# A change to a kernel

A Trainium2 kernel in raw Bass. Each change is traced through the code before it is run; then its result is given, and at the end why.

## The inputs

The reference program's inputs, by name, type and shape:

~~~text
x: float32 [16, 512, 128]
adj: float32 [512, 512]
L0_gnn_alpha_train: float32 [512]
L0_gnn_w: float32 [128, 128]
L0_gnn_d: float32 [128]
L0_gnn_fc_in_w: float32 [128, 128]
L0_gnn_fc_in_b: float32 [128]
L1_gnn_W1: float32 [128, 128]
L1_gnn_b1: float32 [128]
L1_gnn_W2: float32 [128, 128]
L1_gnn_b2: float32 [128]
~~~

## The kernel

This version passes the check below. Parts that the changes do not touch are left out, as marked.

~~~python
import math
import numpy as np
import concourse.bass as bass
from concourse import mybir
from contextlib import ExitStack
F32 = mybir.dt.float32
ALU = mybir.AluOpType
ACT = mybir.ActivationFunctionType
AX = mybir.AxisListType
P = 128
N = 512
T = N // P
# ... lines 13 to 15 left out
STEPS = 8
BINOMIAL = [[math.comb(n, i) for i in range(STEPS + 1)] for n in range(STEPS + 1)]
DT = 1.0 / STEPS
LEAF = 16
# ... lines 20 to 29 left out
PANEL = 16
# ... lines 31 to 57 left out
class Chain:
    def __init__(self, eng, sem):
        self.eng, self.sem, self.n = eng, sem, 0
# ... lines 61 to 63 left out
    def post(self, ins):
        ins.then_inc(self.sem, 1)
        self.n += 1
    def sync(self):
        self.eng.wait_ge(self.sem, self.n)
    def mark(self, ins):
        self.post(ins)
        return self.n
    def wait(self, number):
        self.eng.wait_ge(self.sem, number)
    def restart(self):
        self.sync()
        self.eng.sem_clear(self.sem)
        self.n = 0
# ... lines 78 to 82 left out
def eig_gnn(nc, x, adj, alpha, w, d, fcw, fcb, W1, b1, W2, b2, consts, out, stop=99):
    ctx = ExitStack()
    with ctx:
        def sb(name, shape):
            return ctx.enter_context(nc.sbuf_tensor(name, shape, F32))
        def sem(name):
            return ctx.enter_context(nc.semaphore(name))
        ps = [ctx.enter_context(nc.psum_tensor(f"ps{i}", [P, N], F32)) for i in range(8)]
        ident = sb("ident", [P, P + 1])
        iota = sb("iota", [P, N])
        G = sb("G", [P, STEPS, P])
# ... lines 94 to 98 left out
        lower = sb("lower", [P, P])
        before = sb("before", [P, T, N])
        notafter = sb("notafter", [P, T, N])
        ones = sb("ones", [P, P])
# ... lines 103 to 106 left out
        dcol = sb("dcol", [P, 1])
# ... lines 108 to 117 left out
        cI = sb("cI", [P, P])
        sparks = sb("sparks", [P, P])
        swap = sb("swap", [2 * PANEL, 2 * PANEL])
        A = sb("A", [P, T, N])
        AsT = sb("AsT", [P, T, N])
        UR = sb("UR", [P, 2 * T * N])
# ... lines 124 to 129 stand in the diff
        erow = sb("erow", [P, N + 2])
        am = sb("am", [P, N + 8])
        qrow = sb("qrow", [P, N])
        small = sb("small", [P, 64])
        NL = N // LEAF
# ... lines 135 to 155 left out
        c4 = sb("c4", [P, 16, T])
        tables_loaded = sem("tables_loaded")
        adj_loaded = sem("adj_loaded")
        weights_loaded = sem("weights_loaded")
# ... lines 160 to 165 left out
        adj_transposed = sem("adj_transposed")
        degrees_ready = sem("degrees_ready")
        degree_roots_ready = sem("degree_roots_ready")
        inverse_roots_ready = sem("inverse_roots_ready")
        inverse_roots_row_ready = sem("inverse_roots_row_ready")
# ... lines 171 to 181 stand in the diff
        y_ready = sem("y_ready")
        cy_ready = sem("cy_ready")
        z_ready = sem("z_ready")
        s_ready = sem("s_ready")
        panel_ready = sem("panel_ready")
        panel_copied = sem("panel_copied")
        panel_added = sem("panel_added")
# ... lines 189 to 192 left out
        householder_chain = sem("householder_chain")
# ... lines 194 to 220 left out
        gate_ready = sem("gate_ready")
        scaled_adj_ready = sem("scaled_adj_ready")
        leaf_vectors_ready = sem("leaf_vectors_ready")
        constants_ready = sem("constants_ready")
        euler_ready = sem("euler_ready")
        euler_stored = sem("euler_stored")
        powers_ready = sem("powers_ready")
        offsets_ready = sem("offsets_ready")
        offsets_scaled = sem("offsets_scaled")
        terms_ready = sem("terms_ready")
# ... lines 231 to 305 left out
        def while_leaves_left(eng, more, ready, sweep, after=None):
# ... lines 307 to 309 left out
            with eng.Fori(0, CHUNKS):
                eng.reg_load(left, more[0:1, 0:1].bitcast(mybir.dt.int32))
                with eng.If_ne(left, 0):
                    with eng.Fori(0, SWEEPS):
                        sweep()
                    if after:
# ... lines 316 to 325 stand in the diff
        mats = [A, Vt]
        def tiles_on(k):
            return slice((k + 1) // P, T)
        def window_of(k):
            tp = (k + 1) // P
            return tp, T - tp, (k + 1) % P
        def panels():
            for kb in range(PANEL, N - 1, PANEL):
                tp, n_on, pp = window_of(kb)
                if kb + 3 + n_on < N - 1:
                    yield kb, tp, n_on
        first_pair, current = [0] * N, [0] * N
        for i, (kb, tp, n_on) in enumerate(panels()):
            for k in range(kb + 3 + n_on, N):
                first_pair[k], current[k] = kb, (i + 1) % 2
        panel_at = {kb: (i, tp, n_on) for i, (kb, tp, n_on) in enumerate(panels())}
        def panel_stage(k):
            kb = k - k % PANEL
            if kb in panel_at and k - kb < 3 + panel_at[kb][2]:
                return (kb, k - kb) + panel_at[kb]
            return None
# ... lines 347 to 353 stand in the diff
        ones_chain = h[:, 2, 3 * N:3 * N + 36].rearrange("p (t v) -> p t v", t=T)
        offset_cols, binomials, offsets = (h[:, 2, 3 * N + 40 + 12 * i:3 * N + 49 + 12 * i] for i in range(3))
        offset_rows = h[0:STEPS + 1, 2, 3 * N + P:3 * N + 2 * P]
        ones_rows = h[0:STEPS + 1, 3, 3 * N:4 * N]
        offset_field = sib[:, 0:T, :]
        terms = [G[:, i, :] for i in range(STEPS)] + [fcwT[:, :]]
# ... lines 360 to 366 left out
        def _(sp):
            sp.dma_start(m1[:, :, :], adj.rearrange("(j p) n -> p j n", p=P)).then_inc(adj_loaded, 16)
            sp.dma_start(ident[:, :], consts["c_ident"]).then_inc(tables_loaded, 16)
            sp.dma_start(lower[:, :], consts["c_lower"]).then_inc(tables_loaded, 16)
            sp.dma_start(al4[:, :], alpha.rearrange("(j p) -> p j", p=P), allow_slow_non_contiguous=True).then_inc(alpha_loaded, 16)
            for dst, src in ((dcol, d), (b1col, b1), (fcbcol, fcb)):
                sp.dma_start(dst[:, :], src.rearrange("(p o) -> p o", o=1)).then_inc(weights_loaded, 16)
            sp.dma_start(b2_r[:, :], b2.partition_broadcast(P)).then_inc(weights_loaded, 16)
            for dst, src in ((wmat, w), (fcw_s, fcw), (W1s, W1), (W2s, W2)):
                sp.dma_start(dst[:, :], src).then_inc(weights_loaded, 16)
# ... lines 377 to 411 left out
        def _(pe):
# ... lines 413 to 432 left out
            def euler():
# ... lines 434 to 515 left out
                for grp in range(4):
                    cols = slice(grp * N, (grp + 1) * N)
                    for i in range(4):
# ... lines 519 to 527 left out
                        for mat in (Mt, M2t):
                            pe.wait_ge(euler_stored, n - 1)
# ... lines 530 to 537 left out
                    for third in (2, 1, 0):
                        for m in range(T):
                            pe.wait_ge(euler_stored, n if m == 0 else n - 1)
# ... lines 541 to 548 left out
                            for i in range(4):
                                for r in range(STEP3):
                                    last = nc.tensor.matmul(ps[6 + n % 2][:, tile(i)], Zt[r][i][:, tile(m)], terms[STEP3 * third + r],
                                                            start=(third == 2 and r == 0), stop=(r == STEP3 - 1 and (third == 2 or i == 3)))
                                if i < 3:
                                    yield
# ... lines 555 to 560 stand in the diff
                tp, n_on, pp = window_of(k)
                first, npend = first_pair[k], k - first_pair[k]
                final = k == N - 2
# ... lines 564 to 613 stand in the diff
                    if step == 0 and adds_done:
                        pe.wait_ge(panel_added, adds_done)
                    if step < 2:
                        if step == 1:
                            pe.wait_ge(panel_copied, 2 * index + 1)
# ... lines 619 to 627 stand in the diff
                        if step == 2:
                            pe.wait_ge(panel_copied, 2 * index + 2)
                        else:
                            pe.wait_ge(panel_added, adds_done)
# ... lines 632 to 639 stand in the diff
            nc.tensor.matmul(ps[0][:, 0:1], ident[:, 0:1].broadcast_to([P, P]), small[:, 40:41], start=True, stop=True)
            for j in range(T):
                at = slice(max(j * P, 1), (j + 1) * P)
                last = nc.tensor.matmul(ps[0][:, at], ones[:, :], junk[:, at], start=True, stop=True)
# ... lines 644 to 646 left out
            def count_left():
                take(pe, left_ready)
                nc.tensor.matmul(ps[0][0:1, 0:1], qs[:, 8:9], ones[0:NL, 0:1], start=True, stop=True).then_inc(left_summed, 1)
# ... lines 650 to 658 left out
            for li, b in enumerate(LEVELS):
                final = b == N
# ... lines 661 to 793 left out
        def _(pool):
            nc.gpsimd.memset(UR[:, :], 0.0).then_inc(pairs_zeroed, 1)
# ... lines 796 to 799 left out
            for j in range(STEPS + 1):
                nc.gpsimd.memset(binomials[:, j:j + 1], float(BINOMIAL[STEPS][j]))
            pool.wait_ge(tables_loaded, 16 * 2)
            ts(cI[:, :], ident[:, 0:P], (1.0 - DT) / DT, None, ALU.mult)
# ... lines 804 to 829 stand in the diff
            pool.wait_ge(tridiagonal_ready, 1)
            z(nc.gpsimd.tensor_copy(Vt[:, :, :], pairs[:, :, :, 0]))
            z.restart()
            nc.gpsimd.tensor_copy(U, Vt[:, :, :]).then_inc(vectors_packed, 1)
            cos_r, nsin_r = rots[:, 1, :], rots[:, 2, :]
            over_rows = lambda v: v.unsqueeze(1).broadcast_to([NL, LEAF, LEAF])
            def products():
                z.post(tt(zcos[:, :, :], Zr[:, :, :], over_rows(cos_r), ALU.mult))
# ... lines 838 to 856 left out
        def _(act):
            def layernorm_scalar(done):
                for j in range(T):
# ... lines 860 to 863 left out
                    nc.scalar.activation(lnv[:, 1, :], lnv[:, 0, :], ACT.Sqrt).then_inc(deviations_ready, 1)
# ... lines 865 to 868 left out
            def euler():
# ... lines 870 to 917 left out
                nc.scalar.activation(ones_rows, ps[6 + n % 2][0:STEPS + 1, :], ACT.Copy).then_inc(euler_stored, 1)
# ... lines 919 to 921 left out
                nc.scalar.activation(offset_rows, ps[6 + n % 2][0:STEPS + 1, tile(0)], ACT.Copy).then_inc(euler_stored, 1)
# ... lines 923 to 925 left out
                nc.scalar.activation(offset_field, ps[6 + n % 2][:, :].rearrange("p (t n) -> p t n", t=T), ACT.Copy).then_inc(euler_stored, 1)
                n += 1
                yield
                for grp in range(4):
                    cols = slice(grp * N, (grp + 1) * N)
                    for i in range(4):
                        for r in range(STEP3):
# ... lines 933 to 935 left out
                            nc.scalar.activation(Zt[r][i], ps[6 + n % 2][:, :], ACT.Copy).then_inc(euler_stored, 1)
                            n += 1
                            yield
                    for third in (2, 1, 0):
                        for m in range(T):
                            for _ in range(3 if third == 2 else 7):
                                yield
                            act.wait_ge(euler_ready, n + 1)
                            nc.scalar.activation(middle[:, m, :] if third == 1 else h[:, m, cols], ps[6 + n % 2][:, :],
                                                 ACT.Copy).then_inc(euler_stored, 1)
                            n += 1
# ... lines 947 to 957 stand in the diff
                    kb, step, index, t0, n0 = stage
                    if step < 2 + n0:
# ... lines 960 to 970 stand in the diff
            if stop <= 2:
                return
            def sweep():
                take(act, shift_square_ready)
                nc.scalar.activation(qs[:, 1:2], qs[:, 0:1], ACT.Sqrt).then_inc(shift_root_ready, 1)
                take(act, pair_square_ready)
                nc.scalar.activation(qs[:, 3:4], qs[:, 2:3], ACT.Sqrt).then_inc(pair_root_ready, 1)
                take(act, sweep_squares_ready)
                nc.scalar.activation(roots[:, 1, :, :], roots[:, 0, :, :], ACT.Sqrt).then_inc(sweep_roots_ready, 1)
# ... lines 980 to 986 left out
            for li, b in enumerate(LEVELS):
                act.wait_ge(z_squares_ready, li + 1)
                nc.scalar.activation(rows[9][:, 1:N + 1], rows[4][:, 1:N + 1], ACT.Sqrt).then_inc(z_roots_ready, 1)
# ... lines 990 to 995 left out
                nc.scalar.activation(lanes[:, 30, :], lanes[:, 29, :], ACT.Sqrt).then_inc(lengths_ready, 1)
# ... lines 997 to 1028 left out
        def _(dve):
# ... lines 1030 to 1072 left out
            h_ = Chain(dve, householder_chain)
            dve.wait_ge(pairs_zeroed, 1)
            dve.wait_ge(constants_ready, 1)
            h_.post(nc.vector.tensor_copy(small[:, 40:41], A[:, 0, 0:1]))
            h_.post(nc.vector.tensor_copy(column_of(0, slice(1, T), 1), A[:, 1:T, 0]))
# ... lines 1078 to 1114 stand in the diff
                    if step < 2 + n0:
                        state["panel"] += 1
                    if step >= 3:
                        j = t0 + step - 3
                        dve.wait_ge(panel_ready, state["panel"] - (1 if step < 2 + n0 else 0))
                        tt(mats[1 - current[k]][:, j, kb:N], mats[current[k]][:, j, kb:N], ps[5][:, kb:N], ALU.add).then_inc(panel_added, 1)
# ... lines 1121 to 1215 stand in the diff
                    op0=ALU.mult, op1=ALU.add).then_inc(x_ready, 1)
            for k in range(N - 1):
                if k == 2:
                    a4, na4 = c4[:, 14, :], c4[:, 15, :]
                    dve.wait_ge(gate_exp_ready, 1)
                    c(ts(a4, c4[:, 13, :], 1.0, None, ALU.add))
                    c(nc.vector.reciprocal(a4, a4))
                    c(ts(a4, a4, 0.5 * DT, None, ALU.mult))
                    ts(na4, a4, -1.0, None, ALU.mult).then_inc(gate_ready, 1)
# ... lines 1225 to 1228 left out
            for j in range(T):
                first = max(j * P, 1)
# ... lines 1231 to 1235 left out
            nc.vector.tensor_copy(NOTE, ones[:, 0:1]).then_inc(diagonal_ready, 1)
            dve.wait_ge(diagonal_row_ready, 1)
            h_(nc.vector.tensor_copy(drow[:, :], ps[0][:, :]))
            nc.vector.tensor_copy(NOTE, ones[:, 0:1]).then_inc(tridiagonal_ready, 1)
# ... lines 1240 to 1311 left out
            first = slice(0, LEAF - 1)
# ... lines 1313 to 1333 left out
            DL, _, EL, DL1, DIF, E4, _, SG1, SG2, DEN, TWO, NTWO, MR = (S1(i) for i in range(12, 25))
# ... lines 1335 to 1413 left out
            def pivots():
                for n, i in enumerate(range(LEAF - 2, -1, -1)):
                    inverse = q.mark(nc.vector.reciprocal(at(TV, i + 1), at(QV if n else AV, i + 1)))
# ... lines 1417 to 1560 left out
            for li, b in enumerate(LEVELS):
                nb = N // b
# ... lines 1563 to 1597 left out
                for j in range(T):
# ... lines 1599 to 1602 left out
                    else:
                        g.post(ts(m3[:, j, win], keyr[:, win], key4[:, j:j + 1], None, ALU.is_lt, ALU.add,
                                  accum_out=r1[:, j:j + 1]))
# ... lines 1606 to 1709 left out
                if b < P:
                    tiles = lambda r: r.rearrange("p (q t) -> p q t", t=P)
                    over = lambda m: m.unsqueeze(1).broadcast_to([P, T, P])
# ... lines 1713 to 1799 left out
                for n in range(NEWTON):
                    secular(t4, True, distances)
                    has_f = g.mark(tt(F, sum1, rho4, ALU.mult))
# ... lines 1803 to 1843 left out
                for j in range(T):
                    win = window(b, j)
                    mine = slice(j * P, (j + 1) * P)
# ... lines 1847 to 1924 left out
~~~

## The check

Each version is built for the chip and then run in the instruction-level simulator with its race detector on. The run must end, and the outputs must be finite and agree with the reference within bounds. A version can fail by a data race, a semaphore race, a deadlock, NaN or inf, wrong values, a read of memory that it has not written, or a refusal by the build. The simulator fills memory that was never written with NaN and refuses most reads of bytes that still belong to an earlier tile.

## Change 1, to the kernel above

~~~diff
--- before.py
+++ after.py
@@ -124,6 +124,7 @@
         U = UR[:, 0:T * N].rearrange("p (t n) -> p t n", t=T)
         m3 = UR[:, T * N:2 * T * N].rearrange("p (t n) -> p t n", t=T)
         pairs = UR[:, :].rearrange("p (t n s) -> p t n s", t=T, s=2)
+        flat = UR[:, :].rearrange("p (t m) -> p t m", t=T)
         m1 = sb("m1", [P, T, N])
         m2 = sb("m2", [P, T, N])
         drow = sb("drow", [P, N])
@@ -171,11 +172,18 @@
         pairs_zeroed = sem("pairs_zeroed")
         x_ready = sem("x_ready")
         row_ready = sem("row_ready")
-        square_ready = sem("square_ready")
-        norm2_ready = sem("norm2_ready")
         root_ready = sem("root_ready")
         xm_ready = sem("xm_ready")
         r_ready = sem("r_ready")
+        e_ready = sem("e_ready")
+        signs_ready = sem("signs_ready")
+        invb_ready = sem("invb_ready")
+        mb_ready = sem("mb_ready")
+        t_ready = sem("t_ready")
+        beta_ready = sem("beta_ready")
+        u1_ready = sem("u1_ready")
+        u_ready = sem("u_ready")
+        y_done = sem("y_done")
         y0_ready = sem("y0_ready")
         dots_ready = sem("dots_ready")
         pivot_row_ready = sem("pivot_row_ready")
@@ -316,10 +324,10 @@
                         after()
                     take(eng, ready)
         NOTE = small[:, 23:24]
-        S0, RN, Q, RQ, HRQ, RB, SG, GT, SGB, INVB, BETA, U1, TMP, K2, SQ, CPART, HAL, CORR1 = (small[:, i:i + 1] for i in range(18))
-        NA = small[:, 30:32]
-        N2, AL = NA[:, 0:1], NA[:, 1:2]
-        corr, y, z, ucN, tcol, y0, acorr = (c4[:, i, :] for i in range(7))
+        S0, RN, Q, RQ, HK, RB, SG, GT, GZ, INVB, NINVB, U1, TMP, P0, BETAQ, RB0, HAL = (small[:, i:i + 1] for i in range(17))
+        NA, CY = small[:, 44:49], small[:, 50:52]
+        XN, N2, AL = (NA[:, i:i + 1] for i in (2, 3, 4))
+        corr, y, z, ucN, tcol, y0, acorr, yq = (c4[:, i, :] for i in range(8))
         MB, SPART = small[:, 32:33], small[:, 33:34]
         scratch = [junk[:, :], eye[:, :, :].rearrange("p a b -> p (a b)"), leafsel[:, :], iota[:, :]]
         panel_rows = [junk_a[0:2 * PANEL, :], qrow[0:2 * PANEL, :]]
@@ -347,7 +355,7 @@
         def column_of(k, tiles, s):
             return pairs[:, tiles, k, s]
         def euler_units(k):
-            return (0, 0) if k < 8 else (1, 0) if k < 2 * P else (1, 1)
+            return 1 if 8 <= k < 3 * P - 1 else 0
         Mrow, AH = before, notafter
         Mt, M2t, M3t = AsT, m1, m2
         powers = [ident[:, 0:P]] + [h[:, (i // 4), 3 * N + (i % 4) * P:3 * N + (i % 4 + 1) * P] for i in range(STEPS)]
@@ -555,6 +563,15 @@
                             last.then_inc(euler_ready, 1)
                             n += 1
                             yield
+            def reflected_product(k):
+                tp, n_on, pp = window_of(k)
+                pe.wait_ge(z_ready, k + 1)
+                if n_on >= 2:
+                    nc.tensor.matmul(ps[1][:, 0:1], ones[:, :], SPART, start=True, stop=True).then_inc(s_ready, 1)
+                else:
+                    pe.wait_ge(u_ready, k + 1)
+                    nc.tensor.matmul(ps[1][:, 0:1], pairs[:, tp, k, 1:2].broadcast_to([P, P]), pairs[:, tp, k, 0:1],
+                                     start=True, stop=True).then_inc(s_ready, 1)
             state = euler()
             adds_done = 0
             for k in range(N - 1):
@@ -564,50 +581,35 @@
                 x_of = lambda j: pairs[:, j, k, 1:2]
                 one = ident[:, pp:pp + 1]
                 over = lambda col: col.broadcast_to([P, P])
+                def pivot_row():
+                    if npend:
+                        pe.wait_ge(r_ready, k)
+                        nc.tensor.matmul(ps[4][:, 0:2 * npend], over(one), flat[:, tp, 2 * first:2 * k],
+                                         start=True, stop=True).then_inc(pivot_row_ready, 1)
+                if n_on == 1:
+                    reflected_product(k - 1)
                 pe.wait_ge(x_ready, k + 1)
-                if n_on >= 3:
+                if n_on > 1:
                     for j in range(tp, T):
                         last = nc.tensor.transpose(ps[0][:, j * P:(j + 1) * P], over(x_of(j)), ident[:, 0:P])
                     last.then_inc(row_ready, 1)
-                if n_on >= 2:
-                    pe.wait_ge(square_ready, k + 1)
-                    nc.tensor.matmul(ps[1][:, 0:1], ones[:, :], SQ, start=True, stop=True)
-                else:
-                    nc.tensor.matmul(ps[1][:, 0:1], over(x_of(tp)), x_of(tp), start=True, stop=True)
-                nc.tensor.matmul(ps[1][:, 1:2], over(x_of(tp)), one, start=True, stop=True).then_inc(norm2_ready, 1)
-                if n_on < 3 and not final:
-                    if k and current[k] != current[k - 1]:
-                        pe.wait_ge(panel_added, adds_done)
-                    for i in range(n_on):
-                        for j in range(tp, T):
-                            last = nc.tensor.matmul(ps[3][:, i:i + 1], mats[current[k]][:, j, (tp + i) * P:(tp + i + 1) * P], x_of(j),
-                                                    start=(j == tp), stop=(j == T - 1))
-                    last.then_inc(y0_ready, 1)
+                    if k:
+                        reflected_product(k - 1)
                 pe.wait_ge(xm_ready, k + 1)
-                if k:
-                    pe.wait_ge(r_ready, k)
+                pe.wait_ge(e_ready, k + 1)
                 for j in range(tp, T):
-                    last = nc.tensor.matmul(ps[2][:, 0:2 * npend + 2].rearrange("p (l s) -> p l s", s=2), over(x_of(j)),
-                                            pairs[:, j, first:k + 1, ::-1], start=(j == tp), stop=(j == T - 1))
+                    last = nc.tensor.matmul(ps[2][:, 0:2 * npend + 3], over(x_of(j)), flat[:, j, 2 * first:2 * k + 3],
+                                            start=(j == tp), stop=(j == T - 1))
                 last.then_inc(dots_ready, 1)
-                if npend:
-                    nc.tensor.matmul(ps[4][:, 0:2 * npend].rearrange("p (l s) -> p l s", s=2), over(one),
-                                     pairs[:, tp, first:k, ::-1], start=True, stop=True).then_inc(pivot_row_ready, 1)
-                for _ in range(euler_units(k)[0]):
+                if n_on == 1:
+                    if not final:
+                        if current[k] != current[k - 1]:
+                            pe.wait_ge(panel_added, adds_done)
+                        nc.tensor.matmul(ps[3][:, 0:1], mats[current[k]][:, tp, tp * P:(tp + 1) * P], x_of(tp),
+                                         start=True, stop=True).then_inc(y0_ready, 1)
+                    pivot_row()
+                for _ in range(euler_units(k)):
                     next(state, None)
-                if final:
-                    break
-                pe.wait_ge(y_ready, k + 1)
-                if n_on >= 2:
-                    nc.tensor.matmul(ps[3][:, 8:9], ones[:, :], CPART, start=True, stop=True)
-                else:
-                    nc.tensor.matmul(ps[3][:, 8:9], over(y[:, 0:1]), x_of(tp), start=True, stop=True)
-                nc.tensor.matmul(ps[3][:, 9:10], over(y[:, 0:1]), one, start=True, stop=True).then_inc(cy_ready, 1)
-                pe.wait_ge(z_ready, k + 1)
-                if n_on >= 2:
-                    nc.tensor.matmul(ps[4][:, 0:1], ones[:, :], SPART, start=True, stop=True).then_inc(s_ready, 1)
-                else:
-                    nc.tensor.matmul(ps[4][:, 0:1], over(z[:, 0:1]), pairs[:, tp, k, 0:1], start=True, stop=True).then_inc(s_ready, 1)
                 stage = panel_stage(k)
                 if stage:
                     kb, step, index, t0, n0 = stage
@@ -619,9 +621,10 @@
                             nc.tensor.matmul(ps[5][0:2 * PANEL, kb:N], swap[:, :], panel_rows[0][:, kb:N],
                                              start=True, stop=True).then_inc(panel_ready, 1)
                         else:
+                            pe.wait_ge(r_ready, k)
                             for j in range(t0, T):
                                 last = nc.tensor.transpose(ps[5][0:2 * PANEL, j * P:(j + 1) * P],
-                                                           pairs[:, j, kb - PANEL:kb, :].rearrange("p l s -> p (l s)"), ident[:, 0:P])
+                                                           flat[:, j, 2 * (kb - PANEL):2 * kb], ident[:, 0:P])
                             last.then_inc(panel_ready, 1)
                     elif step < 2 + n0:
                         j = t0 + step - 2
@@ -632,8 +635,16 @@
                         nc.tensor.matmul(ps[5][:, kb:N], panel_rows[0][:, j * P:(j + 1) * P], panel_rows[1][:, kb:N],
                                          start=True, stop=True).then_inc(panel_ready, 1)
                         adds_done += 1
-                for _ in range(euler_units(k)[1]):
-                    next(state, None)
+                if final:
+                    break
+                if n_on > 1:
+                    pe.wait_ge(y_ready, k + 1)
+                    nc.tensor.matmul(ps[3][:, 8:10], ones[:, :], CY, start=True, stop=True).then_inc(cy_ready, 1)
+                    pivot_row()
+                else:
+                    pe.wait_ge(y_done, k + 1)
+                    nc.tensor.matmul(ps[3][:, 8:10], over(y[:, 0:1]), flat[:, tp, 2 * k + 1:2 * k + 3],
+                                     start=True, stop=True).then_inc(cy_ready, 1)
             for _ in state:
                 pass
             pe.wait_ge(diagonal_ready, 1)
@@ -804,26 +815,47 @@
             nc.gpsimd.tensor_copy(swap[:, :].rearrange("p (l s) -> p l s", s=2),
                                   ident[0:2 * PANEL, 0:2 * PANEL].rearrange("p (l s) -> p l s", s=2)[:, :, ::-1])
             ts(sparks[:, :], ident[:, 0:P], SPARK, None, ALU.mult).then_inc(constants_ready, 1)
-            pool.wait_ge(weights_loaded, 16 * 8)
-            ts(dcol[:, :], dcol[:, :], 0.0, 1.0, ALU.max, ALU.min).then_inc(constants_ready, 1)
-            pool.wait_ge(gate_ready, 1)
-            for j in range(T):
-                z.post(ts(Mrow[:, j, :], m1[:, j, :], c4[:, 14, j:j + 1], None, ALU.mult))
-            z.sync()
-            for j in range(T):
-                z.post(ts(offset_field[:, j, :], ident[:, 0:P], c4[:, 15, j:j + 1], None, ALU.mult))
-            z.sync()
-            for j in range(T):
-                mine = slice(j * P, (j + 1) * P)
-                last = tt(Mrow[:, j, mine], Mrow[:, j, mine], offset_field[:, j, :], ALU.add)
-            last.then_inc(scaled_adj_ready, 1)
-            pool.wait_ge(euler_stored, 16)
-            tt(offset_cols, offset_cols, binomials, ALU.mult).then_inc(offsets_scaled, 1)
-            for j in range(STEPS - 1, -1, -1):
-                for i in range(STEPS - j):
-                    z(ts(cI[:, :], powers[i], DT * BINOMIAL[i + j][j], None, ALU.mult))
-                    z(tt(terms[j], terms[j], cI[:, :], ALU.add))
-            nc.gpsimd.tensor_copy(small[:, 41:42], ones[:, 0:1]).then_inc(terms_ready, 1)
+            def preparations():
+                pool.wait_ge(weights_loaded, 16 * 8)
+                ts(dcol[:, :], dcol[:, :], 0.0, 1.0, ALU.max, ALU.min).then_inc(constants_ready, 1)
+                pool.wait_ge(gate_ready, 1)
+                yield
+                for j in range(T):
+                    mine = slice(j * P, (j + 1) * P)
+                    z.post(ts(Mrow[:, j, :], m1[:, j, :], c4[:, 14, j:j + 1], None, ALU.mult))
+                    z(ts(offset_field[:, j, :], ident[:, 0:P], c4[:, 15, j:j + 1], None, ALU.mult))
+                    last = tt(Mrow[:, j, mine], Mrow[:, j, mine], offset_field[:, j, :], ALU.add)
+                    if j == T - 1:
+                        last.then_inc(scaled_adj_ready, 1)
+                    yield
+                for _ in range(32):
+                    yield
+                pool.wait_ge(euler_stored, 16)
+                tt(offset_cols, offset_cols, binomials, ALU.mult).then_inc(offsets_scaled, 1)
+                for j in range(STEPS - 1, -1, -1):
+                    for i in range(STEPS - j):
+                        z(ts(cI[:, :], powers[i], DT * BINOMIAL[i + j][j], None, ALU.mult))
+                        z(tt(terms[j], terms[j], cI[:, :], ALU.add))
+                        yield
+                nc.gpsimd.tensor_copy(small[:, 41:42], ones[:, 0:1]).then_inc(terms_ready, 1)
+                yield
+            setup = preparations()
+            for k in range(N - 1):
+                pool.wait_ge(root_ready, 2 * k + 2)
+                z.post(ts(SG, AL, 0.0, 0.5, ALU.is_ge, ALU.subtract))
+                z.post(ts(GZ, XN, 0.0, 0.5, ALU.is_le, ALU.subtract))
+                ts(GT, XN, 0.0, None, ALU.is_gt)
+                z.sync()
+                tt(HAL, AL, SG, ALU.mult)
+                tt(P0, GZ, SG, ALU.mult).then_inc(signs_ready, 1)
+                if window_of(k)[1] > 1:
+                    pool.wait_ge(beta_ready, k + 1)
+                    z(tt(U1, AL, erow[:, k:k + 1], ALU.subtract))
+                    tt(U1, U1, GT, ALU.mult).then_inc(u1_ready, 1)
+                if k >= 4:
+                    next(setup, None)
+                if k % PANEL == PANEL - 1:
+                    z.restart()
             z.restart()
             if stop <= 2:
                 return
@@ -947,11 +979,54 @@
                             yield
             state = euler()
             panel_inputs = 0
+            act.wait_ge(pairs_zeroed, 1)
+            act.wait_ge(tables_loaded, 16 * 2)
+            nc.scalar.activation(flat[:, 0, 2:3], ident[:, 1:2], ACT.Copy).then_inc(e_ready, 1)
             for k in range(N - 1):
-                act.wait_ge(norm2_ready, k + 1)
-                nc.scalar.activation(S0, ps[1][:, 0:1], ACT.Sqrt).then_inc(root_ready, 1)
-                nc.scalar.activation(NA, ps[1][:, 0:2], ACT.Copy).then_inc(root_ready, 1)
-                for _ in range(euler_units(k)[0]):
+                tp, n_on, pp = window_of(k)
+                first, npend = first_pair[k], k - first_pair[k]
+                final = k == N - 2
+                below = lower[:, pp:pp + 1]
+                if n_on > 1:
+                    act.wait_ge(x_ready, k + 1)
+                    nc.scalar.activation(column_of(k, slice(tp + 1, T), 0), column_of(k, slice(tp + 1, T), 1), ACT.Copy)
+                    nc.scalar.activation(pairs[:, tp, k, 0:1], pairs[:, tp, k, 1:2], ACT.Copy, scale=below).then_inc(xm_ready, 1)
+                if not final:
+                    nt, _, npp = window_of(k + 1)
+                    nc.scalar.activation(flat[:, nt, 2 * k + 4:2 * k + 5], ident[:, npp:npp + 1], ACT.Copy).then_inc(e_ready, 1)
+                act.wait_ge(dots_ready, k + 1)
+                nc.scalar.activation(S0, ps[2][:, 2 * npend + 1:2 * npend + 2], ACT.Sqrt).then_inc(root_ready, 1)
+                if npend:
+                    nc.scalar.activation(NA, ps[2][:, 2 * npend - 2:2 * npend + 3], ACT.Copy).then_inc(root_ready, 1)
+                else:
+                    nc.scalar.activation(NA[:, 2:5], ps[2][:, 0:3], ACT.Copy).then_inc(root_ready, 1)
+                if k and window_of(k - 1)[0] != tp:
+                    nc.scalar.activation(pairs[:, tp - 1, k, 0:1], ident[:, 0:1], ACT.Copy, scale=0.0)
+                if not final:
+                    after = (k + 2) % P
+                    act.wait_ge(invb_ready, k + 1)
+                    if n_on > 1:
+                        act.wait_ge(xm_ready, k + 1)
+                        nc.scalar.activation(ucN[:, 0:n_on], column_of(k, slice(tp, T), 0), ACT.Copy, scale=RQ)
+                    nc.scalar.activation(MB, below, ACT.Copy, scale=INVB).then_inc(mb_ready, 1)
+                    act.wait_ge(mb_ready, k + 1)
+                    act.wait_ge(y_done, k + 1)
+                    if n_on > 1:
+                        nc.scalar.activation(yq[:, 0:n_on], y[:, 0:n_on], ACT.Copy, scale=RQ)
+                    if after:
+                        if n_on > 1:
+                            nc.scalar.activation(tcol[:, 1:n_on], y[:, 1:n_on], ACT.Copy, scale=INVB)
+                        nc.scalar.activation(tcol[:, 0:1], y[:, 0:1], ACT.Identity, scale=MB,
+                                             bias=sparks[:, after:after + 1]).then_inc(t_ready, 1)
+                    else:
+                        if n_on > 2:
+                            nc.scalar.activation(tcol[:, 2:n_on], y[:, 2:n_on], ACT.Copy, scale=INVB)
+                        nc.scalar.activation(tcol[:, 1:2], y[:, 1:2], ACT.Identity, scale=INVB,
+                                             bias=sparks[:, 0:1]).then_inc(t_ready, 1)
+                    act.wait_ge(u1_ready, k + 1)
+                    nc.scalar.activation(pairs[:, tp, k, 0:1], ident[:, pp:pp + 1], ACT.Identity, scale=U1,
+                                         bias=pairs[:, tp, k, 0:1]).then_inc(u_ready, 1)
+                for _ in range(euler_units(k)):
                     next(state, None)
                 stage = panel_stage(k)
                 if stage:
@@ -960,11 +1035,8 @@
                         panel_inputs += 1
                     if step < 2:
                         act.wait_ge(panel_ready, panel_inputs)
-                        nc.scalar.activation(panel_rows[step][:, kb if step else t0 * P:N], ps[5][0:2 * PANEL, kb if step else t0 * P:N], ACT.Copy).then_inc(panel_copied, 1)
-                if k == N - 2:
-                    break
-                for _ in range(euler_units(k)[1]):
-                    next(state, None)
+                        nc.scalar.activation(panel_rows[step][:, kb if step else t0 * P:N], ps[5][0:2 * PANEL, kb if step else t0 * P:N],
+                                             ACT.Copy).then_inc(panel_copied, 1)
             for _ in state:
                 pass
             layernorm_scalar(0)
@@ -1078,37 +1150,55 @@
             stt(out=pairs[:, 0, 0, 1:2], in0=A[:, 0, 0:1], scalar=lower[:, 0:1], in1=sparks[:, 1:2],
                 op0=ALU.mult, op1=ALU.add).then_inc(x_ready, 1)
             def corrections(out, tiles, n_on, first, npend, bank, space):
-                wide_pairs = pairs[:, tiles, first:first + npend, :].rearrange("p t l s -> p t (l s)")
+                swapped = bank[:, 0:2 * npend].rearrange("p (l s) -> p l s", s=2)[:, :, ::-1]
                 if n_on == 1:
-                    return h_.mark(stt(out=space[:, 0:2 * npend], in0=wide_pairs[:, 0, :], scalar=1.0, in1=bank[:, 0:2 * npend],
+                    return h_.mark(stt(out=space[:, 0:2 * npend].rearrange("p (l s) -> p l s", s=2),
+                                       in0=pairs[:, T - 1, first:first + npend, :], scalar=1.0, in1=swapped,
                                        op0=ALU.mult, op1=ALU.mult, accum_out=out[:, 0:1]))
-                mine = space[:, 0:n_on * 2 * npend].rearrange("p (t l) -> p t l", t=n_on)
-                h_(tt(mine, wide_pairs, bank[:, 0:2 * npend].unsqueeze(1).broadcast_to([P, n_on, 2 * npend]), ALU.mult))
-                return h_.mark(nc.vector.tensor_reduce(out[:, 0:n_on], mine, AX.X, ALU.add))
-            narrow_from = next(k for k in range(N) if window_of(k)[1] < 3)
+                mine = space[:, 0:n_on * 2 * npend]
+                h_(tt(mine.rearrange("p (t l s) -> p t l s", t=n_on, s=2), pairs[:, tiles, first:first + npend, :],
+                      swapped.unsqueeze(1).broadcast_to([P, n_on, npend, 2]), ALU.mult))
+                return h_.mark(nc.vector.tensor_reduce(out[:, 0:n_on], mine.rearrange("p (t l) -> p t l", t=n_on), AX.X, ALU.add))
+            def next_reflected(k):
+                tp, n_on, pp = window_of(k)
+                on, here = slice(tp, T), slice(0, n_on)
+                first, npend = first_pair[k], k - first_pair[k]
+                mat = mats[current[k]]
+                a1 = AH[:, on, k]
+                if npend:
+                    dve.wait_ge(pivot_row_ready, k)
+                    h_.wait(corrections(acorr, on, n_on, first, npend, ps[4], am[:, 192:384]))
+                    h_(tt(a1, mat[:, on, k + 1], acorr[:, here], ALU.add))
+                else:
+                    h_(nc.vector.tensor_copy(a1, mat[:, on, k + 1]))
+                if k == N - 2:
+                    return
+                if n_on == 1:
+                    h_(stt(out=z[:, here], in0=a1, scalar=erow[:, k:k + 1], in1=y[:, here], op0=ALU.mult, op1=ALU.subtract))
+                    ts(column_of(k, on, 1), z[:, here], RQ, None, ALU.mult).then_inc(z_ready, 1)
+                else:
+                    dve.wait_ge(t_ready, k + 1)
+                    h_(stt(out=column_of(k, on, 1), in0=a1, scalar=BETAQ, in1=yq[:, here], op0=ALU.mult, op1=ALU.subtract))
+                    dve.wait_ge(u_ready, k + 1)
+                    stt(out=am[:, 508:508 + n_on], in0=column_of(k, on, 1), scalar=1.0, in1=column_of(k, on, 0),
+                        op0=ALU.mult, op1=ALU.mult, accum_out=SPART).then_inc(z_ready, 1)
+            narrow_from = next(k for k in range(N) if window_of(k)[1] == 1)
             state = {"panel": 0, "added": 0}
             def householder(k):
                 tp, n_on, pp = window_of(k)
                 on, here = slice(tp, T), slice(0, n_on)
                 first, npend = first_pair[k], k - first_pair[k]
                 mat = mats[current[k]]
+                wide_now = n_on > 1
                 final = k == N - 2
                 x_now, u_now = column_of(k, on, 1), column_of(k, on, 0)
                 beta = erow[:, k:k + 1]
                 below = lower[:, pp:pp + 1]
                 dve.wait_ge(x_ready, k + 1)
-                if n_on >= 2:
-                    stt(out=am[:, 500:500 + n_on], in0=x_now, scalar=1.0, in1=x_now,
-                        op0=ALU.mult, op1=ALU.mult, accum_out=SQ).then_inc(square_ready, 1)
-                if k:
-                    tb, nb, _ = window_of(k - 1)
-                    dve.wait_ge(s_ready, k)
-                    h_(ts(K2, ps[4][:, 0:1], HRQ, None, ALU.mult))
-                    h_(stt(out=z[:, 0:nb], in0=column_of(k - 1, slice(tb, T), 0), scalar=K2, in1=z[:, 0:nb], op0=ALU.mult, op1=ALU.add))
-                    ts(column_of(k - 1, slice(tb, T), 1), z[:, 0:nb], RQ, None, ALU.mult).then_inc(r_ready, 1)
-                if n_on > 1:
-                    h_.post(nc.vector.tensor_copy(column_of(k, slice(tp + 1, T), 0), column_of(k, slice(tp + 1, T), 1)))
-                tt(pairs[:, tp, k, 0:1], pairs[:, tp, k, 1:2], below, ALU.mult).then_inc(xm_ready, 1)
+                if not wide_now:
+                    tt(u_now, x_now, below, ALU.mult).then_inc(xm_ready, 1)
+                if k and window_of(k - 1)[1] > 1:
+                    next_reflected(k - 1)
                 stage = panel_stage(k)
                 if stage:
                     kb, step, index, t0, n0 = stage
@@ -1121,95 +1211,77 @@
                         state["added"] += 1
                 if k and current[k] != current[k - 1]:
                     dve.wait_ge(panel_added, state["added"])
-                if n_on >= 3:
+                if wide_now:
                     w = slice(k + 1, N)
                     dve.wait_ge(row_ready, k + 1)
                     for i in range(n_on):
                         h_.post(stt(out=scratch[i][:, w], in0=mat[:, tp + i, w], scalar=1.0, in1=ps[0][:, w],
                                     op0=ALU.mult, op1=ALU.mult, accum_out=y0[:, i:i + 1]))
-                    has_y0 = h_.n
+                if k:
+                    dve.wait_ge(s_ready, k)
+                    has_hk = h_.mark(ts(HK, ps[1][:, 0:1], RQ, -0.5, ALU.mult, ALU.mult))
                 dve.wait_ge(root_ready, 2 * k + 1)
-                inverse = h_.mark(nc.vector.reciprocal(RB, S0))
+                inverse = h_.mark(nc.vector.reciprocal(RB0, S0))
                 dve.wait_ge(root_ready, 2 * k + 2)
-                has_sign = h_.mark(ts(SG, AL, 0.0, 0.5, ALU.is_ge, ALU.subtract))
+                if k:
+                    tb, nb, _ = window_of(k - 1)
+                    h_.wait(has_hk)
+                    has_fix = h_.mark(stt(out=ps[2][:, 2 * npend - 1:2 * npend], in0=NA[:, 0:1], scalar=HK, in1=NA[:, 1:2],
+                                          op0=ALU.mult, op1=ALU.add))
+                    if nb == 1:
+                        dve.wait_ge(u_ready, k)
+                    stt(out=column_of(k - 1, slice(tb, T), 1), in0=column_of(k - 1, slice(tb, T), 0), scalar=HK,
+                        in1=column_of(k - 1, slice(tb, T), 1), op0=ALU.mult, op1=ALU.add).then_inc(r_ready, 1)
                 h_.wait(inverse)
-                h_.post(stt(out=RN, in0=N2, scalar=RB, in1=S0, op0=ALU.mult, op1=ALU.add))
-                h_.wait(has_sign)
-                has_rn = h_.mark(tt(HAL, AL, SG, ALU.mult))
+                has_rn = h_.mark(stt(out=RN, in0=N2, scalar=RB0, in1=S0, op0=ALU.mult, op1=ALU.add))
+                if npend and not final:
+                    dve.wait_ge(r_ready, k)
+                    h_.wait(has_fix)
+                    has_corr = corrections(corr, on, n_on, first, npend, ps[2], am[:, 0:192])
+                dve.wait_ge(signs_ready, k + 1)
                 h_.wait(has_rn)
                 has_q = h_.mark(stt(out=Q, in0=RN, scalar=HAL, in1=N2, op0=ALU.mult, op1=ALU.add))
                 has_rb = h_.mark(nc.vector.reciprocal(RB, RN))
+                if not final:
+                    if not wide_now:
+                        dve.wait_ge(y0_ready, k + 1 - narrow_from)
+                    source = y0[:, here] if wide_now else ps[3][:, here]
+                    if npend:
+                        h_.wait(has_corr)
+                        tt(y[:, here], source, corr[:, here], ALU.add).then_inc(y_done, 1)
+                    else:
+                        h_.sync()
+                        nc.vector.tensor_copy(y[:, here], source).then_inc(y_done, 1)
                 h_.wait(has_q)
                 has_rq = h_.mark(nc.vector.reciprocal(RQ, Q))
-                dve.wait_ge(dots_ready, k + 1)
-                if not final:
-                    if npend:
-                        has_corr = corrections(corr, on, n_on, first, npend, ps[2], am[:, 0:192])
-                    if n_on < 3:
-                        dve.wait_ge(y0_ready, k + 1 - narrow_from)
-                    source = y0[:, here] if n_on >= 3 else ps[3][:, here]
-                    if npend:
-                        h_.wait(has_corr)
-                        got_y = tt(y[:, here], source, corr[:, here], ALU.add)
-                    else:
-                        h_.sync()
-                        got_y = nc.vector.tensor_copy(y[:, here], source)
-                    if n_on == 1:
-                        got_y.then_inc(y_ready, 1)
-                    else:
-                        h_(got_y)
-                        stt(out=am[:, 504:504 + n_on], in0=y[:, here], scalar=1.0, in1=x_now,
-                            op0=ALU.mult, op1=ALU.mult, accum_out=CPART).then_inc(y_ready, 1)
-                h_(ts(GT, ps[2][:, 2 * npend + 1:2 * npend + 2], 0.0, None, ALU.is_gt))
-                has_f = h_.mark(ts(SGB, GT, -8.0, 4.0, ALU.mult, ALU.add))
-                if not final:
+                if wide_now:
+                    dve.wait_ge(y_done, k + 1)
+                    h_.post(tt(CY[:, 1:2], y[:, 0:1], ident[:, pp:pp + 1], ALU.mult))
+                    stt(out=am[:, 504:504 + n_on], in0=y[:, here], scalar=1.0, in1=x_now,
+                        op0=ALU.mult, op1=ALU.mult, accum_out=CY[:, 0:1]).then_inc(y_ready, 1)
+                h_.wait(has_rb)
+                stt(out=INVB, in0=P0, scalar=8.0, in1=RB, op0=ALU.mult, op1=ALU.mult).then_inc(invb_ready, 1)
+                h_.post(stt(out=NINVB, in0=P0, scalar=-8.0, in1=RB, op0=ALU.mult, op1=ALU.mult))
+                if wide_now:
+                    ts(beta, RN, P0, 2.0, ALU.mult, ALU.mult).then_inc(beta_ready, 1)
+                    dve.wait_ge(beta_ready, k + 1)
                     h_.wait(has_rq)
-                    dve.wait_ge(xm_ready, k + 1)
-                    h_.post(ts(ucN[:, here], u_now, RQ, -1.0, ALU.mult, ALU.mult))
-                    h_.post(ts(HRQ, RQ, -0.5, None, ALU.mult))
-                h_.wait(has_f)
-                h_(tt(SGB, SGB, SG, ALU.mult))
-                has_invb = h_.mark(tt(INVB, SGB, RB, ALU.mult))
-                has_beta = h_.mark(ts(beta, RN, SGB, 0.25, ALU.mult, ALU.mult))
-                if not final:
-                    h_.wait(has_invb)
-                    has_mb = h_.mark(ts(MB, below, INVB, None, ALU.mult))
-                    h_.wait(has_beta)
-                    has_u1 = h_.mark(stt(out=U1, in0=AL, scalar=beta, in1=GT, op0=ALU.subtract, op1=ALU.mult))
-                    after = (k + 2) % P
-                    if n_on == 1:
-                        dve.wait_ge(y_ready, k + 1)
-                    if after:
-                        h_.wait(has_mb)
-                        h_.post(stt(out=tcol[:, 0:1], in0=y[:, 0:1], scalar=MB, in1=sparks[:, after:after + 1], op0=ALU.mult, op1=ALU.add))
-                        if n_on > 1:
-                            h_.post(ts(tcol[:, 1:n_on], y[:, 1:n_on], INVB, None, ALU.mult))
-                    else:
-                        h_.post(stt(out=tcol[:, 1:2], in0=y[:, 1:2], scalar=INVB, in1=sparks[:, 0:1], op0=ALU.mult, op1=ALU.add))
-                        if n_on > 2:
-                            h_.post(ts(tcol[:, 2:n_on], y[:, 2:n_on], INVB, None, ALU.mult))
-                    h_.wait(has_u1)
-                    has_u = h_.mark(stt(out=pairs[:, tp, k, 0:1], in0=ident[:, pp:pp + 1], scalar=U1, in1=pairs[:, tp, k, 0:1],
-                                        op0=ALU.mult, op1=ALU.add))
-                a1 = AH[:, on, k]
-                if npend:
-                    dve.wait_ge(pivot_row_ready, k)
-                    h_.wait(corrections(acorr, on, n_on, first, npend, ps[4], am[:, 192:384]))
-                    has_a1 = h_.mark(tt(a1, mat[:, on, k + 1], acorr[:, here], ALU.add))
+                    h_.post(tt(BETAQ, beta, RQ, ALU.mult))
                 else:
-                    has_a1 = h_.mark(nc.vector.tensor_copy(a1, mat[:, on, k + 1]))
+                    h_(ts(beta, RN, P0, 2.0, ALU.mult, ALU.mult))
+                    if not final:
+                        stt(out=U1, in0=AL, scalar=beta, in1=GT, op0=ALU.subtract, op1=ALU.mult).then_inc(u1_ready, 1)
+                        dve.wait_ge(xm_ready, k + 1)
+                        h_.post(ts(ucN[:, here], u_now, RQ, None, ALU.mult))
+                    dve.wait_ge(y_done, k + 1) if not final else None
+                    next_reflected(k)
                 if final:
                     return
+                dve.wait_ge(cy_ready, k + 1)
                 h_.sync()
-                got_z = stt(out=z[:, here], in0=a1, scalar=beta, in1=y[:, here], op0=ALU.mult, op1=ALU.subtract)
-                if n_on == 1:
-                    got_z.then_inc(z_ready, 1)
-                else:
-                    h_(got_z)
-                    stt(out=am[:, 508:508 + n_on], in0=z[:, here], scalar=1.0, in1=u_now,
-                        op0=ALU.mult, op1=ALU.mult, accum_out=SPART).then_inc(z_ready, 1)
-                dve.wait_ge(cy_ready, k + 1)
-                h_(stt(out=TMP, in0=INVB, scalar=ps[3][:, 8:9], in1=ps[3][:, 9:10], op0=ALU.mult, op1=ALU.subtract))
+                has_tmp = h_.mark(stt(out=TMP, in0=NINVB, scalar=ps[3][:, 8:9], in1=ps[3][:, 9:10], op0=ALU.mult, op1=ALU.add))
+                dve.wait_ge(t_ready, k + 1)
+                h_.wait(has_tmp)
                 on_next = tiles_on(k + 1)
                 off = on_next.start - tp
                 stt(out=column_of(k + 1, on_next, 1), in0=ucN[:, off:n_on], scalar=TMP, in1=tcol[:, off:n_on],
~~~

### Trace

1. Inventory in diff order.
- Adds `flat`, a view of UR: `flat[:, t, 2n+s]` is `pairs[:, t, n, s]`.
- Drops square_ready and norm2_ready. Adds e_ready, signs_ready, invb_ready, mb_ready, t_ready, beta_ready, u1_ready, u_ready and y_done.
- Renumbers `small` scalars (0 to 16, NA at 44:49, CY at 50:52) and adds yq at c4 slot 7.
- `euler_units` returns one number, 1 for k in 8..382.
- PE: s product in ps[1]; dots in ps[2] with 2*npend+3 columns; y0 and cy in ps[3]; pivot row in ps[4]; panel transpose from flat.
- Pool: setup becomes a generator stepped once per k from k=4; sign scalars and wide U1 go to Pool.
- ACT: xm (wide), unit columns, NA, ucN (wide), MB, yq, tcol and u.
- DVE: `next_reflected`, a correction written into ps[2], and separate wide and narrow tails.

2. Dots layout. At k=0, first=0 and npend=0: the moving operand is flat columns 0..2, holding masked x, x and the unit column. ACT writes column 2 from `ident[:, 1:2]`, matching pp=1. For k=1 it writes column 4, the last of 0..4. At k=510 the slice ends at 1023 of 1024. NA takes 2*npend-2..2*npend+2: u·x, r·x, xm·x, x·x, e·x. XN, N2 and AL pick 2, 3 and 4. Does k>0 with npend=0 occur? A switched `first_pair` starts at kb+3+n_on, so npend is at least 3 there. The indices are sound.

3. Could a unit column remain in an old tile? At k=127 the window moves to tile 1, while column 127 slot 0 was set in tile 0. `if k and window_of(k - 1)[0] != tp` zeroes tile tp-1. ACT overwrites a unit column at k only after having waited for dots_ready k at the previous trip. Nothing stale is read.

4. ACT wide chain. ucN reads xm after `act.wait_ge(xm_ready, k + 1)`. RQ precedes INVB in DVE order, and ScalarE/VectorE queues are strict FIFO, per the Trainium skill's PSUM page; invb_ready comes from the later instruction. MB is waited through mb_ready and y through y_done. The u update follows ucN on the same queue, then waits u1_ready. Its in-place bias is one column, and ACT has already waited for both the xm write and the dots read.

5. Does Pool read GT too early? GT has no chain mark, but HAL and P0 follow it; signs_ready leads DVE to beta_ready, which Pool awaits, and `z(tt(U1...))` stands between as well. The cores work on their own partitions and these operands are partition-aligned, so the crossing-core hazard does not arise. NA reuse is held because ACT passed u1_ready for the previous k before overwriting NA.

6. PSUM. DVE writes `ps[2][:, 2 * npend - 1:2 * npend]` after root_ready 2k+2, which follows both ACT reads. The next PE write of ps[2] waits for xm_ready and x_ready of the next trip, issued after DVE is past its ps[2] reads. The s write to ps[1] at trip k+1 comes after z_ready, later than DVE's earlier HK read. Four-byte dtypes throughout, one PSUM input in that stt at most (the inputs are NA and the scalar HK).

7. Counters at the wide-to-narrow switch. k=382 has tp=2, n_on=2; k=383 has tp=3, n_on=1. xm_ready reaches 383 from ACT and 384 from DVE; the DVE increment follows x_ready, itself behind t_ready from ACT, which is after ACT's xm. u1_ready comes from Pool up to 383 and from DVE for 384. DVE has waited `u_ready` 383 in `next_reflected(382)`, which follows Pool's increment. PE at 383 waits z_ready 383 before using SPART, and DVE supplies it after x_ready. No semaphore race there.

8. Setup against euler. Pool reaches scaled_adj_ready at k=8 and awaits euler_stored 16 at k=41; terms_ready comes at k=77. At a given k Pool needs only dots, NA and (wide) beta, none of which needs cy. Whether PE asks for offsets_scaled or terms_ready before those trips depends on left-out euler lines, so no finding rests on it.

9. Narrow tail at k=383 on DVE: `stt(out=U1, ...).then_inc(u1_ready, 1)`, then `dve.wait_ge(xm_ready, k + 1)`, then `h_.post(ts(ucN[:, here], u_now, RQ, None, ALU.mult))`. Here u_now is `pairs[:, 3, 383, 0]`. ACT meanwhile runs `act.wait_ge(u1_ready, k + 1)` and writes `pairs[:, tp, k, 0:1]`, tp=3: the same column. Is there an order between DVE's read and ACT's write?

10. ACT's waits before that write are dots_ready 384, invb_ready 384, mb_ready, y_done 384 and u1_ready 384. All DVE increments among them are issued before the ucN read. ACT never waits for householder_chain, where the read is posted. In the other direction, DVE's only wait between U1 and the read is xm_ready, already met by DVE's own earlier increment. u_ready is waited for this k only on the next trip. Neither order is enforced.

11. Do the values differ? ACT adds `ident[:, pp] * U1` at partition pp, so the bytes may change when U1 is nonzero, and the access conflict exists regardless. In the wide branch the ucN read sits on ACT before MB, and ACT waits for `mb_ready` before the update, so that wait protects it. The removed code kept both on DVE, with the u write issued after ucN. Nothing replaces that order in the narrow branch. It recurs for k=383..509.

12. Remaining narrow reads. PE's s product waits z_ready and u_ready. The r update has `if nb == 1: dve.wait_ge(u_ready, k)`. The cy product reads y after y_done and the unit column before the next x_ready. At k=510 U1, ucN and the u write are skipped on both sides, so the last trip has neither hazard nor hang.

13. Weighing. Indices, PSUM use and shared counters close. The hidden euler schedule leaves a hang possible but unshown. The unordered read and write of the narrow u column is structural, first met at k=383. The forecast is a data race between DVE's ucN read and ACT's u update.

Verdict before the run: it fails with a data race (chance of passing: 10 in 100).

### Result

The version failed with a data race.

~~~text
RaceCondition: Single-core race (core 0)
WRITE(UR) without proper synchronization with prior op READ(UR) which is DVE instruction #10454, but this WRITE is only synchronized with DVE instructions through #10453.
Prior Instruction I-45857 : DVE TensorScalarPtr wait:S[xm_ready]>=384 out=[dt.float32@c4_set+12:[[64, 128], [1, 1]]] in=[dt.float32@UR_set+3838:[[4096, 128], [1024, 1]], dt.float32@small_set+3:[[64, 128], [1, 1]]] op0=AluOpType.mult reverse0=False op1=AluOpType.bypass reverse1=False apply_transpose=False is_tensor_scalar_addr=False is_scalar_tensor_tensor=False is_tensor_tensor_scan=False negate_second_output=False  update:S[householder_chain]++1
Current Instruction I-22387 : ACT Activation wait:S[u1_ready]>=384 out=[dt.float32@UR_set+3838:[[4096, 128], [1, 1]]] in=[dt.float32@ident_set:[[129, 128], [1, 1]], dt.float32@UR_set+3838:[[4096, 128], [1, 1]], dt.float32@small_set+11:[[64, 128], [1, 1]], 0] func=ActivationFunctionType.Identity  update:S[u_ready]++1
~~~

## Trying a fix

Steps 9 and 10 hold: #10454 is DVE's ucN read, #10453 the U1 write, both at UR+3838's trip 383. The read must finish before u1_ready. Likewise the narrow r write overtakes PE's cy read of x; column 511 keeps its unit entry, zero before.

~~~diff
--- before.py
+++ after.py
@@ -996,4 +996,6 @@
                     nc.scalar.activation(flat[:, nt, 2 * k + 4:2 * k + 5], ident[:, npp:npp + 1], ACT.Copy).then_inc(e_ready, 1)
                 act.wait_ge(dots_ready, k + 1)
+                if final:
+                    nc.scalar.activation(pairs[:, T - 1, N - 1, 0:1], ident[:, 0:1], ACT.Copy, scale=0.0)
                 nc.scalar.activation(S0, ps[2][:, 2 * npend + 1:2 * npend + 2], ACT.Sqrt).then_inc(root_ready, 1)
                 if npend:
@@ -1176,4 +1178,5 @@
                 if n_on == 1:
                     h_(stt(out=z[:, here], in0=a1, scalar=erow[:, k:k + 1], in1=y[:, here], op0=ALU.mult, op1=ALU.subtract))
+                    dve.wait_ge(cy_ready, k + 1)
                     ts(column_of(k, on, 1), z[:, here], RQ, None, ALU.mult).then_inc(z_ready, 1)
                 else:
@@ -1271,7 +1274,7 @@
                     h_(ts(beta, RN, P0, 2.0, ALU.mult, ALU.mult))
                     if not final:
+                        dve.wait_ge(xm_ready, k + 1)
+                        h_(ts(ucN[:, here], u_now, RQ, None, ALU.mult))
                         stt(out=U1, in0=AL, scalar=beta, in1=GT, op0=ALU.subtract, op1=ALU.mult).then_inc(u1_ready, 1)
-                        dve.wait_ge(xm_ready, k + 1)
-                        h_.post(ts(ucN[:, here], u_now, RQ, None, ALU.mult))
                     dve.wait_ge(y_done, k + 1) if not final else None
                     next_reflected(k)
~~~

The u update now follows a completed ucN read through u1_ready. PE's cy needs only y_done and earlier events, so the earlier cy_ready wait should close no cycle. The zero write follows PE's last read of column 511 and precedes root_ready, which leads to tridiagonal_ready. No count changes. The remaining risk is another narrow-tail race or a stall between the left-out euler lines and Pool's setup; passing looks likelier than not. Chance of passing: 72 in 100.

The patched version passed the check.

The pass confirms that the reported race is gone. The patched version was not run on a chip, and no hunk was tested alone. "overtakes" claims too much: before the patch the narrow r write could overtake PE's cy read, but no run showed that it did. The patch cures the fault. Its `h_(` waits for completion where issue order suffices, while the r write's new wait orders a read and a write that the code left unordered. The risk in the euler lines was a guess.

## Why change 1 failed

The deciding rule, from the message and the code, is that a semaphore raised by a compute instruction covers its carrier and the compute that precedes it on that queue, not the next instruction. Before the change, both the ucN read and the u update ran on DVE in that order, and the chain wait in `h_(tt(SGB, SGB, SG, ALU.mult))` between them covered the read, so the old value was protected.

VectorE's queue is strict FIFO by the Trainium skill's PSUM page, so U1 issued after the ucN read makes `u1_ready` cover it. The skill's architecture page calls unsynchronised access to the same memory by two engines a real hazard, so a chip is exposed too: a late read would take the updated u. How often the timing would lose is not run.

The trace in hindsight. The forecast was right. Steps 9 and 10 decided it, with the exact pair.

Step 3 is false: "ACT overwrites a unit column" fails from k=384, where DVE's `tt(u_now, ...)` does so; at k=383 the unit lies in tile 2 and ACT still clears it. "Nothing stale is read" is also false: the unit written at k=509 in flat column 1022, `pairs[:, 3, 511, 0]`, is never cleared there, and Pool copies it to Vt. The patched version clears it before the last trip's `root_ready` increments, which lead through DVE to `tridiagonal_ready`. The check never reported this entry, so its effect on the values is not shown.

Step 2 is wrong to name the second `NA` product r·x: at the dots of trip k the column still holds the value before its correction, and DVE forms r·x only with the `stt` that writes `ps[2]`. The indices are not affected.

Step 12's "reads y after y_done and the unit column" omits x. The operand `flat[:, tp, 2 * k + 1:2 * k + 3]` starts with x, and DVE could overwrite x with r before `cy_ready`. The patched version writes r after that wait; no run reported this pair.

Step 8 rested on left-out euler lines; the simulator pass shows no hang there in the patched version.

To carry over. When an in-place update moves to another engine, check that, in every branch, a semaphore it awaits is raised by the last old-value read on the first engine or by something ordered after that read. For a multi-column operand, list each column's later overwrite and the wait that holds it back.
